# A change to a kernel

A Trainium2 kernel in Tile. Each change is traced through the code before it is run; then its result is given, and at the end why.

## The inputs

From the reference program:

~~~python
kernel_name = 'mk_gnn_resnorm_d4_gnn_r32_29bca6'
~~~

The reference program's inputs, by name, type and shape:

~~~text
x: float32 [3125, 128]
src: int32 [100000]
dst: int32 [100000]
edge_attr_32: float32 [100000, 32]
edge_attr_64: float32 [100000, 64]
edge_weight: float32 [100000]
L0_gnn_msg_w1: float32 [320, 128]
L0_gnn_msg_b1: float32 [128]
L0_gnn_ln1_g: float32 [128]
L0_gnn_ln1_b: float32 [128]
L0_gnn_msg_w2: float32 [128, 128]
L0_gnn_msg_b2: float32 [128]
L0_gnn_upd_w1: float32 [256, 128]
L0_gnn_upd_b1: float32 [128]
L0_gnn_ln2_g: float32 [128]
L0_gnn_ln2_b: float32 [128]
L0_gnn_upd_w2: float32 [128, 128]
L0_gnn_upd_b2: float32 [128]
L1_gnn_beta: float32 [1]
L1_gnn_eps: float32 [1]
L2_gnn_W1: float32 [160, 256]
L2_gnn_b1: float32 [256]
L2_gnn_g1: float32 [256]
L2_gnn_be1: float32 [256]
L2_gnn_W2: float32 [256, 128]
L2_gnn_b2: float32 [128]
L2_gnn_Wu: float32 [256, 128]
L2_gnn_bu: float32 [128]
L2_gnn_gu: float32 [128]
L2_gnn_beu: float32 [128]
L3_gnn_W: float32 [128, 256]
L3_gnn_b: float32 [128]
~~~

## The kernel

This version passes the check below. Parts that the changes do not touch are left out, as marked.

~~~python
# ... lines 1 to 5 stand in the diff
from concourse import mybir
from concourse.bass import ds
from concourse._compat import with_exitstack
F32 = mybir.dt.float32
BF = mybir.dt.bfloat16
I32 = mybir.dt.int32
I16 = mybir.dt.int16
F16 = mybir.dt.float16
AF = mybir.ActivationFunctionType
OP = mybir.AluOpType
# ... lines 16 to 18 left out
D = 128
NW = 25
NP = NW * 128
NPX = NP + 128
NT = 782
LAST = E - 128 * (NT - 1)
NG = 98
HT = 4
NH = 196
NQ = 391
WIN = 64
EPS = 1e-5
# ... lines 31 to 34 left out
def mid(ap, n):
    return ap[:, None, :].to_broadcast([ap.shape[0], n, ap.shape[1]])
def last(ap, n):
    return ap[:, :, None].to_broadcast([ap.shape[0], ap.shape[1], n])
def pn(t):
    return LAST if t == NT - 1 else 128
def half_tiles(h):
    return range(h * HT, min(NT, h * HT + HT))
def pair_tiles(q):
    return range(2 * q, min(NT, 2 * q + 2))
@with_exitstack
def gnn_kernel(ctx, tc, a, out):
    nc = tc.nc
    ctx.enter_context(tc.manual_schedule())
    V, S, T, G, SP = nc.vector, nc.scalar, nc.tensor, nc.gpsimd, nc.sync
    def pool(name, bufs=1, space=None, stack=ctx):
        kw = {} if space is None else {"space": space}
        return stack.enter_context(tc.tile_pool(name=name, bufs=bufs, **kw))
    P = pool("persist")
    DR = pool("dram", space=bass.MemoryType.DRAM)
    tab0 = DR.tile([NPX, 3 * D], F32, name="tab0")
# ... lines 56 to 61 stand in the diff
    lrow = DR.tile([NG, 1024], BF, name="lrow")
    erow = DR.tile([NG, 1024], F32, name="erow")
    accd = [DR.tile([NPX, D + 1], F32, name=f"accd{k}") for k in range(NACC)]
    def flat(d, c0, n, p=128):
        return bass.AP(tensor=d.tensor, offset=d.offset + c0, ap=[[0, p], [1, n]])
    ji = P.tile([128, 128], I32, name="ji")
    G.iota(ji, pattern=[[1, 128]], base=0, channel_multiplier=-1)
    iota_row = P.tile([128, 128], F32, name="iota_row")
    G.iota(iota_row, pattern=[[1, 128]], base=0, channel_multiplier=0, allow_small_or_imprecise_dtypes=True)
    iota_col = P.tile([128, 1], F32, name="iota_col")
    G.iota(iota_col, pattern=[[1, 1]], base=0, channel_multiplier=1, allow_small_or_imprecise_dtypes=True)
    ident = P.tile([128, 128], F32, name="ident")
    V.tensor_scalar(ident, ji, 0.0, None, op0=OP.is_equal)
    ident16 = P.tile([128, 128], F16, name="ident16")
    V.tensor_scalar(ident16, ji, 0.0, None, op0=OP.is_equal)
    ident_bf = P.tile([128, 128], BF, name="ident_bf")
    V.tensor_scalar(ident_bf, ji, 0.0, None, op0=OP.is_equal)
# ... lines 79 to 96 left out
    rel = P.tile([128, NT], F32, name="rel")
# ... lines 98 to 101 left out
    baserow = P.tile([1, NH], I32, name="baserow")
    SP.dma_start(baserow, bass.AP(tensor=a["dst_r"].tensor, offset=a["dst_r"].offset, ap=[[0, 1], [512, NH]]))
# ... lines 104 to 113 left out
        SP.dma_start(based, bass.AP(tensor=a["dst_r"].tensor, offset=a["dst_r"].offset, ap=[[0, 128], [512, NH]]))
# ... lines 115 to 124 left out
        V.tensor_scalar(ti, src_i, 127, None, op0=OP.bitwise_and)
        V.tensor_copy(l_f, ti)
        ti2 = W.tile([128, NT], I32, name="ti2")
        V.tensor_scalar(ti2, src_i, 7, None, op0=OP.arith_shift_right)
# ... lines 129 to 141 left out
        V.tensor_tensor(lst, dst_f, dstn_f, op=OP.not_equal)
        V.scalar_tensor_tensor(rell, rel, 1.0, lst, op0=OP.add, op1=OP.mult)
# ... lines 144 to 150 left out
        V.tensor_scalar(li, src_r, 127, None, op0=OP.bitwise_and)
# ... lines 152 to 165 left out
        V.tensor_tensor(dp_f, dr_f, dp_f0, op=OP.not_equal)
# ... lines 167 to 169 left out
        V.tensor_tensor(dp_f, dr_f, dp_f0, op=OP.is_lt)
# ... lines 171 to 182 left out
        V.tensor_scalar(e_c, w_c, beta, None, op0=OP.mult)
        V.tensor_reduce(mn, e_c, axis=AX.X, op=OP.min)
# ... lines 185 to 192 left out
        V.tensor_scalar(e_c, w_c, beta, emin, op0=OP.mult, op1=OP.subtract)
# ... lines 194 to 200 left out
    def centered(pl, dst, src, k, n):
        mu = pl.tile([128, 1], F32, name="mu")
        V.tensor_reduce(mu[:k], src, axis=AX.X, op=OP.add)
        V.tensor_scalar(mu[:k], mu[:k], -1.0 / n, None, op0=OP.mult)
        V.tensor_scalar(dst, src, mu[:k], None, op0=OP.add)
    def transpose_nodes(psp, dst, src):
        for i0 in range(0, NW, 4):
            k = min(4, NW - i0)
            ps = psp.tile([128, 512], F32, name="ps")
            for j in range(k):
                T.transpose(ps[:, j * 128:(j + 1) * 128], src[:, i0 + j, :], ident)
# ... lines 212 to 217 stand in the diff
            S.activation(r, var, AF.Sqrt, bias=eps_c[:p])
            V.reciprocal(r, r)
# ... lines 220 to 231 stand in the diff
        mv = wk.tile([128, 4, 2], F32, name="mv")
        for j in range(k):
            V.bn_stats(st6[:, j, :], src[:, j, :])
            V.bn_aggr(mv[:, j, :], st6[:, j, :])
        rs = rstd(wk, mv[:, :k, 1], k, newton)
# ... lines 237 to 245 stand in the diff
    stab = P.tile([128, NW], F32, name="stab")
    V.memset(stab, 0.0)
    for k in range(NACC):
        SP.dma_start(accd[k].rearrange("(i p) d -> p i d", p=128),
# ... lines 250 to 256 stand in the diff
    idx_all = P.tile([128, NT], I32, name="idx_all")
    srcp = P.tile([128, NT], F32, name="srcp")
    pw = P.tile([128, 1], F32, name="pw")
    pwi = P.tile([128, 1], F32, name="pwi")
    for t, sg in ((pw, -1.0), (pwi, 1.0)):
        pe = P.tile([128, 1], F32, name="pe" if sg < 0 else "pei")
        V.tensor_scalar(pe, iota_col, sg * 8388608.0, (127.0 - sg * 63.0) * 8388608.0, op0=OP.mult, op1=OP.add)
        V.tensor_copy(t.bitcast(I32), pe)
    spare = P.tile([128, 1], F32, name="spare")
    V.tensor_scalar(spare, iota_col, float(NP), None, op0=OP.add)
    V.tensor_scalar(srcp, src_f, spare, None, op0=OP.subtract)
    nl_f = P.tile([128, NT], F32, name="nl_f")
    V.tensor_scalar(nl_f, l_f, -1.0, None, op0=OP.mult)
    ip1 = P.tile([128, NT], F32, name="ip1")
    V.tensor_scalar(ip1, i_f, 1.0, None, op0=OP.add)
# ... lines 272 to 274 left out
    with ExitStack() as st:
        WP = pool("w0", stack=st)
        wk = pool("wk0", bufs=2, stack=st)
        g1 = load_row(WP, "l0_g1", D)
        b1 = load_row(WP, "l0_b1", D)
        sgn = WP.tile([128, D], F32, name="sgn")
        V.tensor_scalar(sgn, g1, 0.0, None, op0=OP.is_ge)
        V.tensor_scalar(sgn, sgn, 2.0, -1.0, op0=OP.mult, op1=OP.add)
        ag = P.tile([128, D], F32, name="ag")
        V.tensor_tensor(ag, g1, sgn, op=OP.mult)
# ... lines 285 to 291 left out
        V.tensor_scalar(le, cr, 16.0, None, op0=OP.is_le)
        bp = P.tile([128, D], F32, name="bp")
        V.tensor_tensor(bp, b1, le, op=OP.mult)
        V.tensor_scalar(le, le, 1.0, 16.0, op0=OP.subtract, op1=OP.mult)
        V.tensor_tensor(le, le, ag, op=OP.mult)
        V.tensor_tensor(bp, bp, le, op=OP.add)
        w1 = WP.tile([128, 2, D], F32, name="w1")
# ... lines 299 to 311 left out
        for k in range(6):
            wr = P.tile([128, 2, D], F32, name=f"wr{k}")
            SP.dma_start(wr[64:128], Wc)
            wrs.append(wr)
        b1c = WP.tile([128, D], F32, name="b1c")
        centered(wk, b1c, mb, 128, D)
        V.tensor_tensor(b1c, b1c, sgn, op=OP.mult)
        with ExitStack() as st2:
            psp = pool("ps0", bufs=2, space=bass.MemoryType.PSUM, stack=st2)
            transpose_nodes(psp, xT, xs)
            for i in range(NW):
                ps = psp.tile([128, 3 * D], F32, name="pst")
                T.matmul(ps, xT[:, i * 128:(i + 1) * 128], Wab.rearrange("p k d -> p (k d)"), start=True, stop=True)
                tw = wk.tile([128, 3, D], F32, name="tw")
                psv = ps.rearrange("p (k d) -> p k d", d=D)
                V.tensor_tensor(tw[:, 0:3:2, :], psv[:, 0:3:2, :], mid(b1c, 2), op=OP.add)
# ... lines 328 to 333 stand in the diff
            OH = pool("oh0", bufs=2, stack=st2)
            YB = pool("y0", bufs=1, stack=st2)
            SM = pool("s0", bufs=3, stack=st2)
            PH = pool("ph0", bufs=5, space=bass.MemoryType.PSUM, stack=st2)
            PF = pool("pf0", bufs=1, space=bass.MemoryType.PSUM, stack=st2)
# ... lines 339 to 341 left out
            for y in ybufs:
                V.memset(y[:, :, 2 * D:2 * D + 1], 1.0)
                V.tensor_copy(y[:, :, YW - 1:YW], mid(pw, 2))
            junk = YB.tile([128, HT, 128], F32, name="junk")
            jscr = YB.tile([128, D], F32, name="jscr")
            pmt = PC.tile([128, 2, HT, 2, NW], F32, name="pm")
            pms = [pmt[:, k] for k in range(2)]
            LDS, GS, O1, HS, YS, RS, PSF, PCS = {}, {}, {}, {}, {}, {}, {}, {}
# ... lines 350 to 353 left out
            def load(h):
                n = len(half_tiles(h)) * 128
                c = h * 512
                relT = LD.tile([WIN, 512], BF, name="relT")
                SP.dma_start(relT[:, :n], flat(relrow, c, n, WIN))
                s16 = LD.tile([128, 512], I16, name="s16b")
                SP.dma_start(s16[:, :n], flat(srcrow, c, n))
                er = LD.tile([128, 512], F32, name="erb")
                SP.dma_start(er[:, :n], flat(erow, c, n))
                oe = LD.tile([128, 512], F32, name="oe")
                SP.dma_start(oe[64:128, :n], a["ea64T"][:, c:c + n])
                b = SP.value_load(baserow[0:1, h:h + 1], min_val=0, max_val=NP)
                wr = wrs[h % 6]
                SP.dma_start(wr[0:WIN], tab0[ds(b, WIN), D:3 * D].rearrange("p (k d) -> p k d", d=D))
                LDS[h] = (relT, s16, er, oe, wr)
            def gather(q):
                gt = GP.tile([128, 2, 2 * D], F32, name="gt")
# ... lines 371 to 374 left out
            def one_hots(h):
                relT, s16, er, oe, _ = LDS[h]
                ts = half_tiles(h)
                k, t0 = len(ts), ts[0]
                eq = OH.tile([128, HT, 128], F32, name="eq", bufs=5)
                oh = OH.tile([128, HT, WIN], F32, name="oh", bufs=5)
# ... lines 381 to 385 left out
            def hot_lane(h):
                ts = half_tiles(h)
# ... lines 388 to 394 left out
            def maxima(h):
                ts = half_tiles(h)
                k, t0 = len(ts), ts[0]
                er, eq = LDS.pop(h)[2], O1[h][1]
                gm = SM.tile([128, HT], F32, name="gm", bufs=6)
                df = SM.tile([128, HT], F32, name="df")
# ... lines 401 to 409 left out
            def hidden(q):
                h, o = divmod(q, 2)
                oe, wr = LDS[h][3:5]
                gt = GS.pop(q)
                ph = PH.tile([128, 2, 2 * D], F32, name="ph")
# ... lines 415 to 418 left out
                HS[q] = ph
            def squares(q):
                ph = HS[q]
                h, o = divmod(q, 2)
                if o == 0:
                    VS[h] = SM.tile([128, HT, 2], F32, name="var")
                for j in range(len(pair_tiles(q))):
                    for k in range(2):
                        S.activation(jscr, ph[:, j, k * D:(k + 1) * D], AF.Square, scale=D ** -0.5,
                                     accum_out=VS[h][:, 2 * o + j, k:k + 1])
            def newton(h):
                k = len(half_tiles(h)) * 2
# ... lines 431 to 442 stand in the diff
                y = ybufs[q % 3]
                YS[q] = y
                for j in range(len(pair_tiles(q))):
                    for k in range(2):
                        c = (2 * o + j) * 2 + k
                        yield V.scalar_tensor_tensor(y[:, j, k * D:(k + 1) * D], ph[:, j, k * D:(k + 1) * D],
                                                     r[:, c:c + 1], c_bc, op0=OP.mult, op1=OP.max)
            def sums(q):
                h, o = divmod(q, 2)
                oh, eq = O1[h]
                y = YS.pop(q)
                if o == 0:
                    PSF[h] = PF.tile([128, 2 * WIN], F32, name="psf")
                psf = PSF[h]
                t0, t1 = half_tiles(h)[0], half_tiles(h)[-1]
# ... lines 458 to 471 left out
            def rows_out(q):
# ... lines 473 to 477 left out
                ts = pair_tiles(q)
# ... lines 479 to 516 left out
            def raise_max(h):
# ... lines 518 to 523 left out
                yield V.tensor_reduce(mx, pm[:, :k, 0, :].rearrange("p t i -> p i t"), axis=AX.X, op=OP.max)
                yield V.tensor_tensor(new, old, mx, op=OP.max)
                yield V.tensor_tensor(dd[:, 0:k], pm[:, :k, 0, :], mid(new, k), op=OP.subtract)
                yield V.tensor_tensor(dd[:, k], old, new, op=OP.subtract)
            def exp_max(h):
                k = len(half_tiles(h))
                S.activation(DD[h][:, :k + 1], DD[h][:, :k + 1], AF.Exp)
            def add_sums(h):
                k = len(half_tiles(h))
                pm, dd = pms[h % 2], DD.pop(h)
                yield V.tensor_tensor(dd[:, 0:k], dd[:, 0:k], pm[:, :k, 1, :], op=OP.mult)
                yield V.tensor_tensor(dd[:, k], dd[:, k], stab, op=OP.mult)
# ... lines 536 to 552 stand in the diff
                    at(load, h + 4, NH)
                at(gather, q + 4, NQ)
                at(scatter, q - 8, NQ)
                at(hidden, q + 1, NQ)
                at(exps, q - 3, NQ)
                if o == 0:
                    at(exp_max, h - 5, NH)
                at(rows_out, q - 5, NQ)
                at(squares, q, NQ)
                if o == 0:
                    at(hot_lane, h - 3, NH)
                    weave(at(newton, h - 1, NH),
# ... lines 565 to 572 left out
    def softmax_sums():
        GT = 8
        with ExitStack() as st2:
            LD = pool("ld0s", bufs=5, stack=st2)
            OH = pool("oh0s", bufs=3, stack=st2)
            PL = pool("pl0s", bufs=3, space=bass.MemoryType.PSUM, stack=st2)
            PT = pool("pt0s", bufs=2, space=bass.MemoryType.PSUM, stack=st2)
            PS = pool("ps0s", bufs=1, space=bass.MemoryType.PSUM, stack=st2)
# ... lines 581 to 589 left out
            L, A, B, C = {}, {}, {}, {}
            def span(g):
                return range(g * GT, min(NT, g * GT + GT))
            def load(g):
                n = len(span(g)) * 128
                lT = LD.tile([128, 1024], BF, name="lT")
                SP.dma_start(lT[:, :n], flat(lrow, g * 1024, n))
                L[g] = lT
# ... lines 598 to 647 left out
            def at(f, i):
                if 0 <= i < NG:
                    f(i)
# ... lines 651 to 662 left out
    def nodes0():
        with ExitStack() as st2:
            NB = pool("nb0", stack=st2)
# ... lines 666 to 676 left out
            w2 = NB.tile([128, D], F32, name="w2")
            SP.dma_start(w2, a["l0_w2"])
            agc = NB.tile([128, 2], F32, name="agc")
            pst = psA.tile([128, 512], F32, name="ps")
# ... lines 681 to 710 left out
            for i0 in range(0, NW, 4):
                k = min(4, NW - i0)
                sl = slice(i0 * 128, (i0 + k) * 128)
                ps = psA.tile([128, 512], F32, name="ps")
# ... lines 715 to 721 left out
                ps = psA.tile([128, 512], F32, name="ps")
# ... lines 723 to 726 left out
            for i0 in range(0, NW, 4):
                k = min(4, NW - i0)
                pu = psA.tile([128, 4, D], F32, name="ps")
# ... lines 730 to 734 left out
                var = wk.tile([128, 4], F32, name="var")
# ... lines 736 to 738 left out
                var = rstd(wk, var[:, :k], k, False)
# ... lines 740 to 748 left out
                po = psA.tile([128, 4, D], F32, name="ps")
# ... lines 750 to 752 left out
                V.tensor_tensor(nx[:, :k], po[:, :k], mid(ub2, k), op=OP.add)
# ... lines 754 to 756 left out
                for j in range(k):
                    S.activation(sq, xs[:, i0 + j, :], AF.Square, accum_out=ss[:, j:j + 1])
                S.activation(ss[:, :k], ss[:, :k], AF.Sqrt)
                V.scalar_tensor_tensor(ss[:, :k], ss[:, :k], 1e-12, rsum[:, i0:i0 + k], op0=OP.max, op1=OP.mult)
                V.reciprocal(ss[:, :k], ss[:, :k])
                tw = wk.tile([128, 4, D + 1], F32, name="tw")
                V.tensor_tensor(tw[:, :k, 0:D], xs[:, i0:i0 + k], last(ss[:, :k], D), op=OP.mult)
# ... lines 764 to 774 stand in the diff
                    G.indirect_dma_start(out=gt[:, j, :], out_offset=None, in_=tab1,
                                         in_offset=bass.IndirectOffsetOnAxis(ap=src_i[:, t:t + 1], axis=0))
                A[h] = gt
            def weights(h):
                ts = half_tiles(h)
                k, t0 = len(ts), ts[0]
                df = OH.tile([128, HT], F32, name="df")
                V.tensor_tensor(df[:, :k], e_c[:, t0:t0 + k], A[h][:, :k, D], op=OP.subtract)
# ... lines 783 to 810 stand in the diff
            psA = pool("na1", bufs=2, space=bass.MemoryType.PSUM, stack=st2)
            for i0 in range(0, NW, 4):
                k = min(4, NW - i0)
                ps = psA.tile([128, 4, D], F32, name="ps")
                for j in range(k):
                    T.transpose(ps[:, j, :], accT[:, 0, (i0 + j) * 128:(i0 + j + 1) * 128], ident)
                nx = wk.tile([128, 4, D], F32, name="nx")
                V.scalar_tensor_tensor(nx[:, :k], xs[:, i0:i0 + k], eps1, ps[:, :k], op0=OP.mult, op1=OP.add)
                ln_windows(wk, nx, xs, i0, k)
                px = psA.tile([128, 512], F32, name="px")
                for j in range(k):
                    T.transpose(px[:, j * 128:(j + 1) * 128], xs[:, i0 + j, :], ident)
                S.activation(xT[:, i0 * 128:(i0 + k) * 128], px[:, :k * 128], AF.Copy)
                for j in range(k):
                    i = i0 + j
                    pp = psA.tile([128, 2 * D], F32, name="pp")
                    T.matmul(pp, xT[:, i * 128:(i + 1) * 128], w1, start=True, stop=True)
                    tf = wk.tile([128, 2 * D], F32, name="tf")
                    V.tensor_tensor(tf, pp, b1c, op=OP.add)
                    tw = wk.tile([128, 4 * D], F16, name="tw")
                    S.activation(tw[:, 0:2 * D], tf, AF.Copy)
                    V.tensor_tensor(tw[:, 2 * D:], tf, tw[:, 0:2 * D], op=OP.subtract)
                    SP.dma_start(tab2[i * 128:(i + 1) * 128, :], tw)
            V.memset(accT[:, 0], 0.0)
    def weights2(stk):
        WP = pool("w2", stack=stk)
        with tc.tile_pool(name="wk2", bufs=1) as wk, \
                tc.tile_pool(name="pw2", bufs=1, space=bass.MemoryType.PSUM) as pw:
            w1 = WP.tile([128, 2 * D], F32, name="w1")
            SP.dma_start(w1, a["l2_w1"][0:128, :])
            centered(wk, w1, w1, 128, 2 * D)
            b1c = WP.tile([128, 2 * D], F32, name="b1c")
# ... lines 843 to 851 stand in the diff
            V.tensor_reduce(mx[:, 0:1], mx, axis=AX.X, op=OP.max)
            pb = pw.tile([1, 128], F32, name="pb")
            T.transpose(pb, mx[:, 0:1], ident)
# ... lines 855 to 859 left out
            sc = wk.tile([128, 1], F32, name="sc")
            V.reciprocal(sc, pb2)
            for t in (w1, b1c, W1b):
# ... lines 863 to 892 stand in the diff
                    G.indirect_dma_start(out=gt[:, j, :], out_offset=None, in_=tab2,
                                         in_offset=bass.IndirectOffsetOnAxis(ap=src_i[:, t:t + 1], axis=0))
                GS[h] = gt
            def hidden(h):
                eaT = LDS.pop(h)
# ... lines 898 to 904 stand in the diff
            def squares(h):
                var = SM.tile([128, HT], F32, name="var")
# ... lines 907 to 942 stand in the diff
                    S.activation(xh[:, j:j + 2], xh[:, j:j + 2], AF.Gelu)
            def sums(h):
                xh, oh = XS.pop(h), OS.pop(h)
                ts = half_tiles(h)
                psf = PF.tile([128, 2, WIN], F32, name="psf")
                for q in range(2):
                    for j, t in enumerate(ts):
                        p = pn(t)
                        T.matmul(psf[:, q], xh[:p, j, q * D:(q + 1) * D], oh[:p, j, :],
                                 start=(t == ts[0]), stop=(t == ts[-1]))
# ... lines 953 to 982 stand in the diff
            psA = pool("na2", bufs=2, space=bass.MemoryType.PSUM, stack=st2)
            psB = pool("nb2p", bufs=2, space=bass.MemoryType.PSUM, stack=st2)
            w2 = NB.tile([128, 2, D], F32, name="w2")
            SP.dma_start(w2, a["l2_w2"].rearrange("(k p) d -> p k d", p=128))
# ... lines 987 to 990 left out
            for k in range(2):
                centered(wk, Wu[:, k, :], Wu[:, k, :], 128, D)
            bu = NB.tile([1, D], F32, name="bu")
            SP.dma_start(bu, a["l2_bu"])
            centered(wk, bu, bu, 1, D)
# ... lines 996 to 999 left out
            V.tensor_tensor(W3[:, 0, :], W3[:, 0, :], W3[:, 1, :], op=OP.subtract)
            b3 = load_row(NB, "l3_b", D)
            aggT = NB.tile([128, NP], F32, name="aggT")
            for i0 in range(0, NW, 4):
                k = min(4, NW - i0)
# ... lines 1005 to 1011 stand in the diff
            for i0 in range(0, NW, 4):
                k = min(4, NW - i0)
                pu = psA.tile([128, 4, D], F32, name="ps")
# ... lines 1015 to 1019 left out
                var = wk.tile([128, 4], F32, name="var")
                sq = wk.tile([128, D], F32, name="sq")
                for j in range(k):
                    S.activation(sq, pu[:, j, :], AF.Square, scale=D ** -0.5, accum_out=var[:, j:j + 1])
                var = rstd(wk, var[:, :k], k, True)
# ... lines 1025 to 1034 left out
                S.activation(xT[:, i0 * 128:(i0 + k) * 128], px[:, :k * 128], AF.Copy)
                tw = wk.tile([128, 4, D], F32, name="tw")
                for j0 in range(0, k, 2):
# ... lines 1038 to 1041 left out
                        T.matmul(pp[:, j - j0].rearrange("p a d -> p (a d)"), xT[:, i * 128:(i + 1) * 128],
                                 W3.rearrange("p a d -> p (a d)"), start=True, stop=True)
                    S.activation(tw[:, j0:j0 + jn], pp[:, :jn, 1, :], AF.Copy)
# ... lines 1045 to 1050 stand in the diff
            OH = pool("oh3", bufs=3, stack=st2)
            PH = pool("ph3", bufs=2, space=bass.MemoryType.PSUM, stack=st2)
            PB = pool("pb3", bufs=2, space=bass.MemoryType.PSUM, stack=st2)
            PF = pool("pf3", bufs=3, space=bass.MemoryType.PSUM, stack=st2)
# ... lines 1055 to 1057 left out
            LDS, GS, SC, OS, RW, PSF = {}, {}, {}, {}, {}, {}
            def load(h):
                n = len(half_tiles(h)) * 128
                pr = LD.tile([128, 512], BF, name="pr")
                SP.dma_start(pr[:, :n], flat(penrow, h * 512, n))
                LDS[h] = pr
            def gather(h):
                gt = GP.tile([128, HT, D], F32, name="gt")
# ... lines 1066 to 1069 left out
            def turn(h):
                gt = GS.pop(h)
                ph = PH.tile([128, 512], F32, name="ph")
# ... lines 1073 to 1075 left out
            def scan(h):
                nonlocal state
                ts = half_tiles(h)
                k, t0 = len(ts), ts[0]
                n = k * 128
                sc = OH.tile([128, 512], F32, name="sc", bufs=4)
                V.tensor_tensor_scan(sc[:, :n], LDS.pop(h)[:, :n], GS.pop(h)[:, :n], state, OP.add, OP.max)
                state = sc[:, n - 1:n]
                oh = OH.tile([128, HT, WIN], F32, name="oh")
# ... lines 1085 to 1087 left out
            def back(h):
                sc = SC.pop(h)
                k = len(half_tiles(h))
                pb = PB.tile([128, HT, D], F32, name="pb")
                for j in range(k):
                    T.transpose(pb[:, j, :], sc[:, j * 128:(j + 1) * 128], ident)
                rw = OH.tile([128, HT, D], F32, name="rw")
                S.activation(rw[:, :k], pb[:, :k], AF.Copy)
                RW[h] = rw
            def pick(h):
                rw, oh = RW.pop(h), OS.pop(h)
                ts = half_tiles(h)
                psf = PF.tile([128, WIN], F32, name="psf")
                for j, t in enumerate(ts):
                    p = pn(t)
# ... lines 1103 to 1109 stand in the diff
                    f(i)
            for s_ in range(-4, NH + 5):
                at(load, s_ + 3)
                at(gather, s_ + 4)
                at(turn, s_ + 1)
                at(back, s_ - 1)
# ... lines 1116 to 1122 stand in the diff
            for i0 in range(0, NW, 4):
                k = min(4, NW - i0)
                ps = psA.tile([128, 4, D], F32, name="ps")
                for j in range(k):
                    T.transpose(ps[:, j, :], accT[:, 0, (i0 + j) * 128:(i0 + j + 1) * 128], ident)
                nx = wk.tile([128, 4, D], F32, name="nx")
                V.tensor_tensor(nx[:, :k], R3[:, i0:i0 + k], ps[:, :k], op=OP.add)
                V.tensor_tensor(nx[:, :k], nx[:, :k], last(maskc[:, i0:i0 + k], D), op=OP.mult)
                V.tensor_tensor(nx[:, :k], nx[:, :k], xs[:, i0:i0 + k], op=OP.add)
                ot = wk.tile([128, 4, D], F32, name="ot")
                ln_windows(wk, nx, ot, 0, k)
                if i0 + k == NW:
                    SP.dma_start(out[i0 * 128:N, :], ot[:N - i0 * 128, 0, :])
                else:
                    SP.dma_start(out[i0 * 128:(i0 + k) * 128, :].rearrange("(i p) d -> p i d", p=128), ot[:, :k])
# ... lines 1138 to 1152 left out
    def put(dst, reg, val, op):
        V.tensor_tensor(dst[:, ds(reg, 1)], dst[:, ds(reg, 1)], val, op=op)
# ... lines 1155 to 1161 left out
    def gen0():
        with ExitStack() as st2:
            K = pool("gk0", stack=st2)
            B = pool("gb0", stack=st2)
            PS = pool("gp0", space=bass.MemoryType.PSUM, stack=st2)
# ... lines 1167 to 1170 left out
            def body(t, n):
# ... lines 1172 to 1177 left out
                eaT = B.tile([64, 128], F32, name="eaT")
# ... lines 1179 to 1181 left out
                ph = PS.tile([128, 2 * D], F32, name="ph")
# ... lines 1183 to 1185 left out
                var = B.tile([128, 2], F32, name="var")
# ... lines 1187 to 1194 left out
                yt = transposed(B, PS, y, 2)
                for e in range(n):
                    s_ = V.value_load(sr[:, e:e + 1], min_val=0, max_val=NP - 1)
                    d_ = V.value_load(dr[:, e:e + 1], min_val=0, max_val=NP - 1)
# ... lines 1199 to 1210 left out
    def gen1():
        with ExitStack() as st2:
            B = pool("gb1", stack=st2)
            PS = pool("gp1", space=bass.MemoryType.PSUM, stack=st2)
            def body(t, n):
                dr = B.tile([1, 128], I32, name="dr")
                SP.dma_start(dr, flat_row(a["dst_r"], t))
                gs = fetch(B, "gs", tab1, D + 1, index(B, "si", "src_c", t))
                pc = B.tile([128, 1], F32, name="pc")
                V.tensor_copy(pc, e_c[:, ds(t, 1)])
                V.tensor_tensor(pc, pc, gs[:, D:D + 1], op=OP.subtract)
                S.activation(pc, pc, AF.Exp)
                V.tensor_scalar(gs, gs, pc, None, op0=OP.mult)
                yt = transposed(B, PS, gs, 1)
                for e in range(n):
# ... lines 1226 to 1232 stand in the diff
            def body(t, n):
                dr = B.tile([1, 128], I32, name="dr")
                SP.dma_start(dr, flat_row(a["dst_r"], t))
                eaT = B.tile([32, 128], F32, name="eaT")
                SP.dma_start(eaT, a["ea32T"][:, ds(t * 128, 128)])
                gs = fetch(B, "gs", tab2, 4 * D, index(B, "si", "src_c", t), F16)
                ph = PS.tile([128, 2 * D], F32, name="ph")
                T.matmul(ph, ident16, gs[:, 0:2 * D], start=True, stop=False)
                T.matmul(ph, ident16, gs[:, 2 * D:], start=False, stop=False)
                T.matmul(ph, eaT, W1b[0:32], start=False, stop=True)
                var = B.tile([128, 1], F32, name="var")
                xh = B.tile([128, 2 * D], F32, name="xh")
                S.activation(xh, ph, AF.Square, scale=(2 * D) ** -0.5, accum_out=var)
                rs = rstd(B, var, 1, True, eps=epss)
                V.scalar_tensor_tensor(xh, ph, rs[:, 0:1], g1, op0=OP.mult, op1=OP.mult)
                V.tensor_tensor(xh, xh, be1, op=OP.add)
                S.activation(xh, xh, AF.Gelu)
                yt = transposed(B, PS, xh, 2)
# ... lines 1251 to 1257 stand in the diff
            B = pool("gb3", stack=st2)
            PS = pool("gp3", space=bass.MemoryType.PSUM, stack=st2)
            V.memset(accT[:, 0], -1e38)
            def body(t, n):
                dr = B.tile([1, 128], I32, name="dr")
                SP.dma_start(dr, flat_row(a["dst_r"], t))
                gs = fetch(B, "gs", tab3, D, index(B, "si", "src_c", t))
                yt = transposed(B, PS, gs, 1)
                for e in range(n):
                    d_ = V.value_load(dr[:, e:e + 1], min_val=0, max_val=NP - 1)
                    put(accT[:, 0], d_, yt[:, 0, e:e + 1], OP.max)
            each_tile(body)
    def run(fast):
        if fast:
            edges0()
        else:
# ... lines 1274 to 1287 stand in the diff
    with cmp.Else():
        run(False)
def lay_out(i):
    f = lambda n: np.asarray(i[n])
    cols = lambda v: np.ascontiguousarray(np.pad(v, (0, NT * 128 - E), mode="edge").reshape(NT, 128).T)
# ... lines 1293 to 1330 left out
~~~

## The check

Each version is built for the chip and then run in the instruction-level simulator with its race detector on. The run must end, and the outputs must be finite and agree with the reference within bounds. A version can fail by a data race, a semaphore race, a deadlock, NaN or inf, wrong values, a read of memory that it has not written, or a refusal by the build. The simulator fills memory that was never written with NaN and refuses most reads of bytes that still belong to an earlier tile. Tile gives a tile its slot at its first write; tiles of one tag take their slots in the order in which the code first writes them, while other ready work may be reordered; a deadlock over slots is found when the kernel is built. The race detector takes semaphore waits and drains, with what follows from them, as order. Queue order serves between TensorE's matmuls and transposes, except in the row-tile case below; on another engine it does not order a compute instruction's write after an earlier compute instruction's read, whatever the distance. It also counts as data races, when nothing orders them, two engines on one PSUM bank and 32-partition quadrant, reads included; two matmuls from different row tiles of one tiling mode into one bank and quadrant; and two Pool instructions in which different Q7 cores both read or both write the same 16 partitions, the cores being counted from each operand's start partition. A wait on an engine's compute instruction covers its earlier compute instructions. Most reads of SBUF or PSUM bytes last written under another tensor's name are refused, padding included.

## Change 1, to the kernel above

~~~diff
--- before.py
+++ after.py
@@ -1,5 +1,5 @@
 from contextlib import ExitStack
-from itertools import chain
+from itertools import chain, count
 import numpy as np
 import concourse.bass as bass
 import concourse.tile as tile
@@ -56,6 +56,8 @@
     tab1 = DR.tile([NP, D + 1], F32, name="tab1")
     tab2 = DR.tile([NP, 4 * D], F16, name="tab2")
     tab3 = DR.tile([NP, D], F32, name="tab3")
+    ea3 = DR.tile([4, 32, NT * 128], BF, name="ea3")
+    ohd = DR.tile([128, NH * HT, WIN], F32, name="ohd")
     relrow = DR.tile([NG, 1024], BF, name="relrow")
     penrow = DR.tile([NG, 1024], BF, name="penrow")
     srcrow = DR.tile([NG, 1024], I16, name="srcrow")
@@ -212,6 +214,35 @@
             S.activation(dst[:, i0 * 128:(i0 + k) * 128], ps[:, :k * 128], AF.Copy)
     eps_c = P.tile([128, 1], F32, name="eps_c")
     V.memset(eps_c, EPS)
+    def window_bases():
+        held = {}
+        def base(h):
+            g = h // 8
+            if g not in held:
+                held.clear()
+                n = min(8, NH - g * 8)
+                regs = [V.alloc_register(name=f"base{next(serial)}") for _ in range(n)]
+                V.load(regs, baserow[0:1, g * 8:g * 8 + n])
+                held[g] = [V.snap(r, min_val=0, max_val=NP) for r in regs]
+            return held[g][h % 8]
+        return base
+    def weave(*its):
+        live = [chain(*it) if isinstance(it, list) else it for it in its]
+        while live:
+            for it in list(live):
+                if next(it, it) is it:
+                    live.remove(it)
+    serial = count()
+    def rsqrt(r, var, eps, v, t):
+        yield V.tensor_scalar(v, var, eps, None, op0=OP.add)
+        yield V.tensor_scalar(r.bitcast(I32), v.bitcast(I32), -0.5, 1597463007.0, op0=OP.mult, op1=OP.add)
+        yield V.tensor_tensor(t, r, r, op=OP.mult)
+        yield V.scalar_tensor_tensor(t, t, -0.1875, v, op0=OP.mult, op1=OP.mult)
+        yield V.scalar_tensor_tensor(r, t, 0.5625, r, op0=OP.add, op1=OP.mult)
+        yield V.tensor_tensor(t, r, r, op=OP.mult)
+        yield V.scalar_tensor_tensor(t, t, 64.0 / 9.0, v, op0=OP.mult, op1=OP.mult)
+        yield V.scalar_tensor_tensor(t, t, -10.0 / 3.0, t, op0=OP.add, op1=OP.mult)
+        yield V.scalar_tensor_tensor(r, t, 5.0, r, op0=OP.add, op1=OP.mult)
     def rstd(pl, var, k, newton, p=128, eps=EPS):
         r = pl.tile([128, 8], F32, name="rstd")[:p, :k]
         if not newton:
@@ -220,12 +251,8 @@
             return r
         v = pl.tile([128, 8], F32, name="rstd_v")[:p, :k]
         t = pl.tile([128, 8], F32, name="rstd_t")[:p, :k]
-        V.tensor_scalar(v, var, eps, None, op0=OP.add)
-        V.tensor_scalar(r.bitcast(I32), v.bitcast(I32), -0.5, 1597463007.0, op0=OP.mult, op1=OP.add)
-        for _ in range(3):
-            V.tensor_tensor(t, r, r, op=OP.mult)
-            V.scalar_tensor_tensor(t, t, -0.5, v, op0=OP.mult, op1=OP.mult)
-            V.scalar_tensor_tensor(r, t, 1.5, r, op0=OP.add, op1=OP.mult)
+        for _ in rsqrt(r, var, eps, v, t):
+            pass
         return r
     def ln_windows(wk, src, dst, i0, k, newton=False):
         st6 = wk.tile([128, 4, 6], F32, name="st6")
@@ -237,9 +264,9 @@
         for j in range(k):
             V.tensor_scalar(dst[:, i0 + j, :], src[:, j, :], mv[:, j, 0:1], rs[:, j:j + 1],
                             op0=OP.subtract, op1=OP.mult)
-    accT = P.tile([128, 1, NPX], F32, name="accT")
+    accT = P.tile([128, 2, NPX], F32, name="accT")
     cntrow = P.tile([1, NPX], F32, name="cntrow")
-    V.memset(accT[:, 0], 0.0)
+    V.memset(accT, 0.0)
     V.memset(cntrow, 0.0)
     mtab = P.tile([128, NW], F32, name="mtab")
     V.memset(mtab, 0.0)
@@ -250,7 +277,6 @@
                      zero[:, None, :D + 1].to_broadcast([128, NW + 1, D + 1]))
     SP.dma_start(tab0[NP:NPX, :], zero)
     xT = P.tile([128, NP], F32, name="xT")
-    R3 = P.tile([128, NW, D], F32, name="R3")
     eps1 = P.tile([128, 1], F32, name="eps1")
     SP.dma_start(eps1, bc(a["eps"]))
     V.tensor_scalar(eps1, eps1, 2.0, None, op0=OP.add)
@@ -328,6 +354,7 @@
                 S.activation(tw[:, 1, :], psv[:, 1, :], AF.Copy)
                 SP.dma_start(tab0[i * 128:(i + 1) * 128, :], tw.rearrange("p k d -> p (k d)"))
     def edges0():
+        window_base = window_bases()
         with ExitStack() as st2:
             LD = pool("ld0", bufs=5, stack=st2)
             GP = pool("g0", bufs=5, stack=st2)
@@ -431,12 +458,7 @@
                 var = VS.pop(h).rearrange("p a b -> p (a b)")[:, :k]
                 v, r, t = (SM.tile([128, 2 * HT], F32, name=n)[:, :k] for n in ("nv", "nr", "nt"))
                 RR[h] = r
-                yield V.tensor_scalar(v, var, EPS, None, op0=OP.add)
-                yield V.tensor_scalar(r.bitcast(I32), v.bitcast(I32), -0.5, 1597463007.0, op0=OP.mult, op1=OP.add)
-                for _ in range(3):
-                    yield V.tensor_tensor(t, r, r, op=OP.mult)
-                    yield V.scalar_tensor_tensor(t, t, -0.5, v, op0=OP.mult, op1=OP.mult)
-                    yield V.scalar_tensor_tensor(r, t, 1.5, r, op0=OP.add, op1=OP.mult)
+                return rsqrt(r, var, EPS, v, t)
             def clipped(q):
                 h, o = divmod(q, 2)
                 ph, r = HS.pop(q), RR[h]
@@ -536,17 +558,11 @@
                 yield V.tensor_reduce(stab, dd[:, :k + 1].rearrange("p t i -> p i t"), axis=AX.X, op=OP.add)
             def add_window(h):
                 psf = PSF.pop(h)
-                b = V.value_load(baserow[0:1, h:h + 1], min_val=0, max_val=NP)
+                b = window_base(h)
                 yield V.tensor_tensor(accT[:, 0, ds(b, WIN)], accT[:, 0, ds(b, WIN)], psf[:, 0:WIN], op=OP.add)
                 yield V.tensor_tensor(cntrow[:, ds(b, WIN)], cntrow[:, ds(b, WIN)], psf[0:1, WIN:2 * WIN], op=OP.add)
             def at(f, i, n):
                 return f(i) if 0 <= i < n else iter(())
-            def weave(*its):
-                live = [chain(*it) if isinstance(it, list) else it for it in its]
-                while live:
-                    for it in list(live):
-                        if next(it, it) is it:
-                            live.remove(it)
             for q in range(-8, NQ + 13):
                 h, o = divmod(q, 2)
                 if o == 0:
@@ -764,11 +780,34 @@
                 V.tensor_copy(tw[:, :k, D:D + 1], mtab[:, i0:i0 + k, None])
                 SP.dma_start(tab1[i0 * 128:(i0 + k) * 128, :].rearrange("(i p) d -> p i d", p=128), tw[:, :k])
     def edges1():
+        window_base = window_bases()
         with ExitStack() as st2:
             GP = pool("g1", bufs=8, stack=st2)
-            OH = pool("oh1", bufs=3, stack=st2)
+            OH = pool("oh1", bufs=5, stack=st2)
             PF = pool("pf1", bufs=3, space=bass.MemoryType.PSUM, stack=st2)
             A, B, PSF = {}, {}, {}
+            SPL = pool("sp1", bufs=3, stack=st2)
+            XS = {}
+            ea_in = a["ea32T"].rearrange("r (c n) -> (r c) n", c=4)
+            ea_out = ea3.rearrange("k r (c n) -> (r c) k n", c=4)
+            CW = NT * 32
+            def part(c):
+                return c * 512, min(512, CW - c * 512)
+            def split_load(c):
+                c0, n = part(c)
+                XS[c] = SPL.tile([128, 512], F32, name="xe")
+                SP.dma_start(XS[c][:, :n], ea_in[:, c0:c0 + n])
+            def split(c):
+                c0, n = part(c)
+                x = XS.pop(c)
+                o = SPL.tile([128, 4, 512], BF, name="xo")
+                r = SPL.tile([128, 512], F32, name="xr")
+                S.activation(o[:, 0, :n], x[:, :n], AF.Copy)
+                S.activation(o[:, 3, :n], o[:, 0, :n], AF.Copy)
+                V.tensor_tensor(r[:, :n], x[:, :n], o[:, 0, :n], op=OP.subtract)
+                S.activation(o[:, 1, :n], r[:, :n], AF.Copy)
+                V.tensor_tensor(o[:, 2, :n], r[:, :n], o[:, 1, :n], op=OP.subtract)
+                SP.dma_start(ea_out[:, :, c0:c0 + n], o[:, :, :n])
             def gather(h):
                 gt = GP.tile([128, HT, D + 1], F32, name="gt")
                 for j, t in enumerate(half_tiles(h)):
@@ -783,28 +822,36 @@
                 S.activation(df[:, :k], df[:, :k], AF.Exp)
                 oh = OH.tile([128, HT, WIN], F32, name="oh")
                 V.tensor_tensor(oh[:, :k], mid(iota_row[:, :WIN], k), last(rel[:, t0:t0 + k], WIN), op=OP.is_equal)
+                SP.dma_start(ohd[:, t0:t0 + k], oh[:, :k])
                 B[h] = (oh, df)
             def sums(h):
                 ts = half_tiles(h)
                 k = len(ts)
                 gt, (oh, df) = A.pop(h), B.pop(h)
-                V.tensor_tensor(oh[:, :k], oh[:, :k], last(df[:, :k], WIN), op=OP.mult)
+                ow = OH.tile([128, HT, WIN], F32, name="ow")
+                V.tensor_tensor(ow[:, :k], oh[:, :k], last(df[:, :k], WIN), op=OP.mult)
                 psf = PF.tile([128, WIN], F32, name="psf")
                 for j, t in enumerate(ts):
                     p = pn(t)
-                    T.matmul(psf, gt[:p, j, 0:D], oh[:p, j, :], start=(t == ts[0]), stop=(t == ts[-1]))
+                    T.matmul(psf, gt[:p, j, 0:D], ow[:p, j, :], start=(t == ts[0]), stop=(t == ts[-1]))
                 PSF[h] = psf
             def add_window(h):
-                b = V.value_load(baserow[0:1, h:h + 1], min_val=0, max_val=NP)
+                b = window_base(h)
                 V.tensor_tensor(accT[:, 0, ds(b, WIN)], accT[:, 0, ds(b, WIN)], PSF.pop(h), op=OP.add)
             def at(f, i):
                 if 0 <= i < NH:
                     f(i)
-            for s_ in range(-4, NH + 3):
+            for s_ in range(-4, NH + 4):
                 at(gather, s_ + 4)
                 at(weights, s_)
                 at(sums, s_ - 1)
                 at(add_window, s_ - 2)
+                c = s_ // 4
+                if s_ % 4 == 0 and 0 <= c * 512 < CW:
+                    split_load(c)
+                if s_ % 4 == 2 and c >= 1 and (c - 1) * 512 < CW:
+                    split(c - 1)
+            assert not XS
     def nodes1(w1, b1c):
         with ExitStack() as st2:
             wk = pool("nw1", bufs=2, stack=st2)
@@ -843,9 +890,9 @@
             SP.dma_start(b1c, bc(a["l2_b1"]))
             centered(wk, b1c, b1c, 128, 2 * D)
             W1b = WP.tile([128, 2 * D], F32, name="W1b")
-            V.memset(W1b, 0.0)
-            SP.dma_start(W1b[0:32], a["l2_w1"][128:160, :])
-            centered(wk, W1b[0:32], W1b[0:32], 32, 2 * D)
+            for k in range(4):
+                SP.dma_start(W1b[k * 32:k * 32 + 32], a["l2_w1"][128:160, :])
+            centered(wk, W1b, W1b, 128, 2 * D)
             mx = wk.tile([128, 3], F32, name="mx")
             for k, t in enumerate((w1, b1c, W1b)):
                 V.tensor_reduce(mx[:, k:k + 1], t, axis=AX.X, op=OP.max, apply_absolute_value=True)
@@ -863,30 +910,36 @@
                 V.tensor_scalar(t, t, sc, None, op0=OP.mult)
             epss = WP.tile([128, 1], F32, name="epss")
             V.tensor_scalar(epss, sc, sc, EPS, op0=OP.mult, op1=OP.mult)
-        acc1 = WP.tile([128, NPX], F32, name="acc1")
-        V.memset(acc1, 0.0)
-        accs = [accT[:, 0], acc1]
+            Rb = WP.tile([128, 2, 2 * D], BF, name="Rb")
+            wb = wk.tile([128, 2 * D], BF, name="wb")
+            wr = wk.tile([128, 2 * D], F32, name="wr")
+            V.memset(Rb, 0.0)
+            V.tensor_copy(wb, W1b)
+            V.tensor_copy(Rb[0:96, 0], wb[0:96])
+            V.tensor_tensor(wr, W1b, wb, op=OP.subtract)
+            V.tensor_copy(wb, wr)
+            V.tensor_copy(Rb[0:96, 1], wb[0:96])
+            V.tensor_tensor(wr, wr, wb, op=OP.subtract)
+            V.tensor_copy(Rb[96:128, 1], wr[96:128])
         g1 = load_row(WP, "l2_g1", 2 * D)
         be1 = load_row(WP, "l2_be1", 2 * D)
-        eas = []
-        for k in range(5):
-            ea = WP.tile([128, 512], F32, name=f"ea{k}")
-            V.memset(ea, 0.0)
-            eas.append(ea)
-        return WP, accs, g1, be1, w1, b1c, W1b, epss, eas
-    def edges2(WP, accs, g1, be1, w1, b1c, W1b, epss, eas):
+        return g1, be1, w1, b1c, W1b, Rb, epss
+    def edges2(g1, be1, w1, b1c, W1b, Rb, epss):
+        window_base = window_bases()
         with ExitStack() as st2:
             GP = pool("g2", bufs=5, stack=st2)
-            OH = pool("oh2", bufs=4, stack=st2)
+            OH = pool("oh2", bufs=8, stack=st2)
             SM = pool("s2", bufs=4, stack=st2)
             PH = pool("ph2", bufs=3, space=bass.MemoryType.PSUM, stack=st2)
             PF = pool("pf2", bufs=2, space=bass.MemoryType.PSUM, stack=st2)
-            jscr = WP.tile([128, 2 * D], F32, name="jscr")
+            jscr = SM.tile([128, 2 * D], F32, name="jscr", bufs=1)
             LDS, GS, OS, HS, XS, PSF = {}, {}, {}, {}, {}, {}
             def load(h):
                 n = len(half_tiles(h)) * 128
-                LDS[h] = eas[h % 5]
-                SP.dma_start(LDS[h][0:32, :n], a["ea32T"][:, h * 512:h * 512 + n])
+                LDS[h] = GP.tile([128, 512], BF, name="ea")
+                SP.dma_start(LDS[h][:, :n], ea3.rearrange("k r e -> (k r) e")[:, h * 512:h * 512 + n])
+                OS[h] = OH.tile([128, HT, WIN], F32, name="oh")
+                SP.dma_start(OS[h], ohd[:, h * HT:h * HT + HT])
             def gather(h):
                 gt = GP.tile([128, HT, 4 * D], F16, name="gt")
                 for j, t in enumerate(half_tiles(h)):
@@ -898,7 +951,8 @@
                 gt = GS.pop(h)
                 ph = PH.tile([128, HT, 2 * D], F32, name="ph")
                 for j in range(len(half_tiles(h))):
-                    T.matmul(ph[:, j, :], eaT[:, j * 128:(j + 1) * 128], W1b, start=True, stop=False)
+                    for q in range(2):
+                        T.matmul(ph[:, j, :], eaT[:, j * 128:(j + 1) * 128], Rb[:, q], start=(q == 0), stop=False)
                     T.matmul(ph[:, j, :], ident16, gt[:, j, 0:2 * D], start=False, stop=False)
                     T.matmul(ph[:, j, :], ident16, gt[:, j, 2 * D:4 * D], start=False, stop=True)
                 HS[h] = ph
@@ -907,36 +961,21 @@
                 for j in range(len(half_tiles(h))):
                     S.activation(jscr, HS[h][:, j, :], AF.Square, scale=(2 * D) ** -0.5, accum_out=var[:, j:j + 1])
                 HS[h] = (HS[h], var)
-            def one_hot(h):
-                ts = half_tiles(h)
-                k, t0 = len(ts), ts[0]
-                oh = OH.tile([128, HT, WIN], F32, name="oh")
-                V.tensor_tensor(oh[:, :k], mid(iota_row[:, :WIN], k), last(rel[:, t0:t0 + k], WIN), op=OP.is_equal)
-                OS[h] = oh
             def newton(h):
-                if not 0 <= h < NH:
-                    return
                 ph, var = HS[h]
                 k = len(half_tiles(h))
                 v, r, t = (SM.tile([128, HT], F32, name=n)[:, :k] for n in ("nv", "nr", "nt"))
                 HS[h] = (ph, r)
-                yield V.tensor_scalar(v, var[:, :k], epss, None, op0=OP.add)
-                yield V.tensor_scalar(r.bitcast(I32), v.bitcast(I32), -0.5, 1597463007.0, op0=OP.mult, op1=OP.add)
-                for _ in range(3):
-                    yield V.tensor_tensor(t, r, r, op=OP.mult)
-                    yield V.scalar_tensor_tensor(t, t, -0.5, v, op0=OP.mult, op1=OP.mult)
-                    yield V.scalar_tensor_tensor(r, t, 1.5, r, op0=OP.add, op1=OP.mult)
+                return rsqrt(r, var[:, :k], epss, v, t)
             def scaled(h):
-                if not 0 <= h < NH:
-                    return
                 ph, r = HS.pop(h)
                 xh = SM.tile([128, HT, 2 * D], F32, name="xh")
                 k = len(half_tiles(h))
                 XS[h] = xh
                 for j in range(k):
                     yield V.scalar_tensor_tensor(xh[:, j, :], ph[:, j, :], r[:, j:j + 1], g1, op0=OP.mult, op1=OP.mult)
-                for j in range(0, k, 2):
-                    yield V.tensor_tensor(xh[:, j:j + 2], xh[:, j:j + 2], mid(be1, 2), op=OP.add)
+                for j in range(k):
+                    yield V.tensor_tensor(xh[:, j], xh[:, j], be1, op=OP.add)
             def gelus(h):
                 xh = XS[h]
                 for j in range(0, len(half_tiles(h)), 2):
@@ -953,30 +992,19 @@
                 PSF[h] = psf
             def add_window(h):
                 psf = PSF.pop(h)
-                b = V.value_load(baserow[0:1, h:h + 1], min_val=0, max_val=NP)
-                for q in range(2):
-                    V.tensor_tensor(accs[q][:, ds(b, WIN)], accs[q][:, ds(b, WIN)], psf[:, q], op=OP.add)
+                b = window_base(h)
+                yield V.tensor_tensor(accT[:, :, ds(b, WIN)], accT[:, :, ds(b, WIN)], psf, op=OP.add)
             def at(f, i):
-                if 0 <= i < NH:
-                    f(i)
+                return f(i) if 0 <= i < NH else iter(())
             for s_ in range(-4, NH + 5):
                 at(load, s_ + 3)
                 at(gather, s_ + 3)
                 at(hidden, s_)
                 at(sums, s_ - 3)
-                at(add_window, s_ - 4)
-                at(one_hot, s_)
-                nw, sc = newton(s_ - 1), scaled(s_ - 2)
-                live = [nw, sc]
-                while live:
-                    for it in list(live):
-                        try:
-                            next(it)
-                        except StopIteration:
-                            live.remove(it)
+                weave(at(newton, s_ - 1), [at(scaled, s_ - 2), at(add_window, s_ - 4)])
+                at(squares, s_)
                 at(gelus, s_ - 2)
-                at(squares, s_)
-    def nodes2(accs):
+    def nodes2(R3):
         with ExitStack() as st2:
             NB = pool("nb2", stack=st2)
             wk = pool("nw2", bufs=2, stack=st2)
@@ -1005,7 +1033,7 @@
                 sl = slice(i0 * 128, (i0 + k) * 128)
                 ps = psA.tile([128, 512], F32, name="ps")
                 for q in range(2):
-                    T.matmul(ps[:, :k * 128], w2[:, q, :], accs[q][:, sl], start=(q == 0), stop=False)
+                    T.matmul(ps[:, :k * 128], w2[:, q, :], accT[:, q, sl], start=(q == 0), stop=False)
                 T.matmul(ps[:, :k * 128], b2, cntrow[:, sl], start=False, stop=True)
                 S.activation(aggT[:, sl], ps[:, :k * 128], AF.Copy)
             V.memset(accT[:, 0], 0.0)
@@ -1045,6 +1073,7 @@
                     V.tensor_tensor(R3[:, i0 + j0:i0 + j0 + jn], pp[:, :jn, 0, :], mid(b3, jn), op=OP.add)
                 SP.dma_start(tab3[i0 * 128:(i0 + k) * 128, :].rearrange("(i p) d -> p i d", p=128), tw[:, :k])
     def edges3():
+        window_base = window_bases()
         with ExitStack() as st2:
             LD = pool("ld3", bufs=4, stack=st2)
             GP = pool("g3", bufs=5, stack=st2)
@@ -1103,7 +1132,7 @@
                     T.matmul(psf, rw[:p, j, :], oh[:p, j, :], start=(t == ts[0]), stop=(t == ts[-1]))
                 PSF[h] = psf
             def add_window(h):
-                b = V.value_load(baserow[0:1, h:h + 1], min_val=0, max_val=NP)
+                b = window_base(h)
                 V.tensor_tensor(accT[:, 0, ds(b, WIN)], accT[:, 0, ds(b, WIN)], PSF.pop(h), op=OP.add)
             def at(f, i):
                 if 0 <= i < NH:
@@ -1116,7 +1145,7 @@
                 at(pick, s_ - 2)
                 at(add_window, s_ - 3)
                 at(scan, s_)
-    def nodes3():
+    def nodes3(R3):
         with ExitStack() as st2:
             wk = pool("nw3", bufs=2, stack=st2)
             psA = pool("na3", bufs=2, space=bass.MemoryType.PSUM, stack=st2)
@@ -1226,7 +1255,7 @@
                     d_ = V.value_load(dr[:, e:e + 1], min_val=0, max_val=NP - 1)
                     put(accT[:, 0], d_, yt[:, 0, e:e + 1], OP.add)
             each_tile(body)
-    def gen2(WP, accs, g1, be1, w1, b1c, W1b, epss, eas):
+    def gen2(g1, be1, w1, b1c, W1b, Rb, epss):
         with ExitStack() as st2:
             B = pool("gb2", stack=st2)
             PS = pool("gp2", space=bass.MemoryType.PSUM, stack=st2)
@@ -1251,7 +1280,7 @@
                 for e in range(n):
                     d_ = V.value_load(dr[:, e:e + 1], min_val=0, max_val=NP - 1)
                     for q in range(2):
-                        put(accs[q], d_, yt[:, q, e:e + 1], OP.add)
+                        put(accT[:, q], d_, yt[:, q, e:e + 1], OP.add)
             each_tile(body)
     def gen3():
         with ExitStack() as st2:
@@ -1274,14 +1303,15 @@
             gen0()
             softmax_sums()
         nodes0()
-        edges1() if fast else gen1()
         with ExitStack() as stk:
+            R3 = pool("r3", stack=stk).tile([128, NW, D], F32, name="R3")
             w = weights2(stk)
-            nodes1(w[4], w[5])
+            edges1() if fast else gen1()
+            nodes1(w[2], w[3])
             edges2(*w) if fast else gen2(*w)
-            nodes2(w[1])
-        edges3() if fast else gen3()
-        nodes3()
+            nodes2(R3)
+            edges3() if fast else gen3()
+            nodes3(R3)
     bad = nc.values_load(flag[0:1, 0:1], min_val=0, max_val=NG * 2)
     with tc.If(bad < 1) as cmp:
         run(True)
~~~

### Trace

1. Hunks in order.
- Import `count`; new DRAM tiles `ea3` [4,32,100096] bf16 and `ohd` [128,784,64] f32.
- `window_bases` loads up to 8 registers from `baserow`; `weave` moves up; `rsqrt` (9 VectorE ops) replaces three Newton trips in `rstd` and both `newton`s.
- `accT` becomes [128,2,NPX]; `R3` leaves `P`; `add_window` uses `window_base` in all four edge passes.
- `edges1`: `oh1` bufs 5, pool `sp1`, `split_load`/`split` fill `ea3`; `weights` stores `oh` to `ohd`; new tile `ow`; loop ends at NH+4.
- `weights2`: `W1b` replicated four times; new `Rb`, `wb`, `wr`; `acc1` and `eas` removed.
- `edges2`: `load` reads `ea3` and `ohd`; `oh2` bufs 8; two bf16 matmuls with `Rb`; `one_hot` removed; one add over `accT[:, :, ds]`; `squares` before `gelus`.
- `nodes2`, `nodes3`, `gen2`: `accT[:, q]`, `R3` as argument.
- `run`: pool `r3`; `weights2` now precedes `edges1`.

2. `window_bases`. NH=196 gives groups g=0..24; the last has n=min(8,196-192)=4 and reads `baserow[0:1,192:196]`, inside [1,196]. Each pass calls `add_window` with rising h, so `held.clear()` drops only finished groups. Values come through `V.snap`, and names are unique by `serial`. `serial` is bound after the def but before any call. Each pass allocates 196 registers with no printed free. The Trainium skill does not say how many VectorE has; this remains an unquantified build risk.

3. `rsqrt` numerics. With r0 the bit-trick seed, ops 3 to 5 give r1=r0(0.5625-0.1875·v·r0²)=0.375·rN, where rN is one Newton step, error about 0.2%. Then t=r1²·(64/9)·v=0.140625·7.111·y=y, with y=v·rN². Next t=(y-10/3)y, and r=0.375·rN·(5-10y/3+y²)=rN(15/8-5y/4+3y²/8), the cubic step. The error is of order (0.004)³, near fp32 rounding. Values hold.

4. Generators. `newton` now allocates eagerly and returns a generator. In `edges2`, `HS[h]=(ph,r)` is set at the call in step s_=h+1; `squares(h)` ran at s_=h and `scaled(h)` pops at s_=h+2. `add_window` is consumed through `chain` in `weave`. `PSF[h]` is set at s_=h+3 and popped at h+4; the last pop is s_=199, below NH+5=201. PSUM stays at `ph` 2 banks×3 plus `psf` 1×2 = 8 banks.

5. Split schedule. CW=782·32=25024=100096/4, so there are 49 chunks, c=0..48; the last has c0=24576, n=448. `split_load(c)` fires at s_=4c: c=48 at s_=192. At s_=-4, c=-1 fails `0 <= c*512`; at s_=196, 49·512=25088 exceeds CW. `split(c-1)` fires at s_=4c+2: chunk 48 at s_=198, inside `range(-4, 200)`. `assert not XS` holds. `xe` keeps two live tiles against bufs 3.

6. `ea3` layout. `(r c)` merges because the r stride 100096 equals 4·25024. `o[:, 0..3, :n]` are all written: hi, mid, lo, hi. The store covers every k, r and column, so the read `ea3.rearrange("k r e -> (k r) e")[:, h*512:h*512+n]` finds written bytes; for h=195, n=256 ends at 100096. Both DMAs are bf16 to bf16 on SP, with no cast.

7. `Rb` arithmetic. Partitions 0:96 carry hi, mid, lo of the attributes, partitions 96:128 hi again. `Rb[:,0]` is W_hi on 0:96 and the memset's zero on 96:128; `Rb[:,1]` is W_mid on 0:96 and W_lo on 96:128. The sum is (hi+mid+lo)(W_hi+W_mid)+hi·W_lo, accurate to about fp32. Both operands are bf16, and the slices start at partition 0 or 96. `gen2` still reads `W1b[0:32]`, which is loaded.

8. PSUM flags in `hidden`. Tiles j=0,1 share a bank. `start=(q == 0)` for j=1 clears the bank's bits only after group j=0 has issued its `stop=True` matmul. The Trainium skill's "PSUM — Partial Sum Buffer" states that this clears bits, not data, and that matmuls complete in program order. Group 0's result survives.

9. `accT[:, 1]`. `V.memset(accT, 0.0)` writes both planes. The printed `edges0`, `edges1` and `nodes1` lines touch plane 0 only, and `nodes1` ends with `V.memset(accT[:, 0], 0.0)`. `edges2` therefore starts on zeros. `ds(b, WIN)` with b≤3200 ends at 3264≤3328. The add has one PSUM input.

10. Space. `accT` grows by 13312 bytes, `acc1` (13312) and `eas` (10240) go, and `R3` (12800) moves. `oh2` grows by 4 KiB, `ea` adds 5 KiB, `sp1` 24 KiB in `edges1`. Many pools are left out, so the total cannot be formed.

11. `ohd` writes. NH·HT=196·4=784, whereas NT=782. `half_tiles(h)` is `range(h*HT, min(NT, h*HT+HT))`. The store is `SP.dma_start(ohd[:, t0:t0 + k], oh[:, :k])`.
- h=0: k=4, tiles 0..3.
- h=100: tiles 400..403.
- h=195: range(780, 782), k=2, tiles 780 and 781.
No printed line writes `ohd[:, 782:784]`.

12. `ohd` reads. Does the load respect k? `SP.dma_start(OS[h], ohd[:, h * HT:h * HT + HT])` always takes HT=4. For h=0..194 it matches the store. For h=195, issued at s_=192, it reads tiles 780..783: in bounds of 784, but 782 and 783 are 128×2×64×4=65536 bytes never written under `ohd`. The neighbouring `ea` load uses `:n`; this one has no such limit. The removed `one_hot` built only `oh[:, :k]` and had no such read.

13. What becomes of those bytes? `sums` loops over `enumerate(ts)`, so for h=195 it reads `oh[:p, 0..1, :]` only. NaN from tiles 782 and 783 lands in `oh[:, 2:4]` and reaches no matmul or output. The defect is therefore the read itself, which the check lists as a failure. If the simulator merely NaN-fills a fresh DRAM tile and lets a DMA copy it, the run is unharmed. The read occurs on the `run(True)` branch, taken when `bad < 1`; the lines computing `flag` are partly left out.

14. Slots and order for `oh`. In `edges1`, `oh(h)` is written at s_=h and released after the store and `ow` at h+1, within bufs 5. In `edges2`, `oh(h)` loads at h-3 and is last read at h+3: seven live against bufs 8. `ea(h)` lives h-3..h, four against 5. Store and load both name the tile `ohd`, so Tile draws the read-after-write wait.

15. Weighing. Numerics, slots, PSUM banks and flags close. The register count in step 2 and SBUF space in step 10 are possible build refusals that the printed lines do not establish. The one fault shown by the printed lines, on every schedule of the fast branch, is the last `edges2` load reading `ohd[:, 782:784]`, never written. The chance of a pass rests on that copy being tolerated, since its data is unused. The forecast is a failure by a read of unwritten memory near the end of `edges2`.

Verdict before the run: it reads memory that it has not written, or goes out of bounds (chance of passing: 40 in 100).

### Result

The version produced NaN or inf.

~~~text
NonfiniteError: ohd_67 has 16384 nan elements, 50%
~~~

## Trying a fix

Step 12 found this fault: `ohd_67` is the tile `ohd`, and the 16384 NaN elements are 128×2×64, tiles 782 and 783. They are 50% of the 32768 elements that `load(195)` reads. The load needs the store's tile count, since only those tiles exist and are used.

~~~diff
--- before.py
+++ after.py
@@ -940,5 +940,6 @@
                 SP.dma_start(LDS[h][:, :n], ea3.rearrange("k r e -> (k r) e")[:, h * 512:h * 512 + n])
                 OS[h] = OH.tile([128, HT, WIN], F32, name="oh")
-                SP.dma_start(OS[h], ohd[:, h * HT:h * HT + HT])
+                k = n // 128
+                SP.dma_start(OS[h][:, :k], ohd[:, h * HT:h * HT + k])
             def gather(h):
                 gt = GP.tile([128, HT, 4 * D], F16, name="gt")
~~~

For h=195, n=256 gives k=2, so the load reads `ohd[:, 780:782]`, exactly what `weights(195)` stored. `sums` reads only those two tiles of `oh`, and every earlier h keeps k=4. No tile, space or wait is added. The kernel has already been built, which answers the register and space doubts. What remains is a wrong value from any pass, or a race in the last steps of `edges2` or later, which the stop would have hidden. Chance of passing: 88 in 100.

The patched version passed the check.

The run confirms that the narrower load closes the fault and that no second one was hidden behind it in the simulator; the patched version was not run on a chip. The patch cures: the load takes just the tiles that `weights` stored, adds no order, and gives up no overlap and no part of the change. The neighbouring `ea` load already stops at `:n`, and no other printed place needs mending.

## Why change 1 failed

The rule is the check's own: the simulator fills memory that was never written with NaN, and a read of such memory can fail the version. The message shows that a DMA's read of `ohd` falls under it, whether or not anything consumes the copied bytes.

Before the change no such load existed: `one_hot` wrote `oh[:, :k]` on chip and `sums` read only those tiles.

By the code only the checker objects: the read stays inside `ohd`, and `sums` uses `oh[:p, j, :]` for j=0,1 when h=195, so the unwritten bytes reach no matmul (not run on a chip).

The trace in hindsight. Step 12 decided it. Step 13 left open, and the 40 in 100 of step 15 rested on, a simulator that would "let a DMA copy it"; the message shows that the read itself stopped the run, so the report came as NaN in `ohd` although no output consumed it. The result also settles that the `run(True)` branch was taken, which step 13 left to left-out lines. The register doubt of step 2 and the space doubt of step 10 close: the kernel built. The patched version differs only in that load and passed, which supports steps 3 to 9 and 14 in the simulator.

To carry over. When a change stores a per-tile result to a DRAM scratch and reloads it later, compare the store's and the load's extents on the last, short trip. Where nothing else has written the rest, a load wider than the store reads unwritten bytes, and for a float tile such as `ohd` the simulator reports their NaN even when nothing consumes them.
